# A change to a kernel

A Trainium2 kernel in raw Bass. Each change is traced through the code before it is run; then its result is given, and at the end why.

## The inputs

From the reference program:

~~~python
kernel_name = 'mk_vit_tower_d1_tok_img768_r4_f9da10'
~~~

The reference program's inputs, by name, type and shape:

~~~text
x: float32 [64, 3, 224, 224]
L0_tok_ln_gamma: float32 [3840]
L0_tok_ln_beta: float32 [3840]
L0_tok_W: float32 [192, 3840]
L0_tok_b: float32 [192]
L0_attn_w_qkv: float32 [192, 2304]
L0_attn_scale: float32 [12]
L0_attn_w_out: float32 [768, 192]
L0_attn_b_out: float32 [192]
L0_ffn_slot_params: float32 [192, 8, 4]
L0_ffn_scale: float32 []
L0_ffn_W_down: float32 [8, 192, 24]
L0_ffn_b_down: float32 [8, 24]
L0_ffn_W_up: float32 [8, 24, 192]
L0_ffn_b_up: float32 [8, 192]
~~~

## The kernel

This version passes the check below. Parts that the changes do not touch are left out, as marked.

~~~python
import concourse.bass as bass
from concourse import mybir
from concourse.alu_op_type import AluOpType as ALU
from contextlib import ExitStack
import numpy as np
F32 = mybir.dt.float32
BF16 = mybir.dt.bfloat16
ACT = mybir.ActivationFunctionType
AX = mybir.AxisListType
B, CH, IMG = 64, 3, 224
PATCH, HALF = 16, 8
GRID = IMG // PATCH
TOK = GRID * GRID
TC = TOK // 2
WIN = PATCH + 2 * HALF
NBLK = IMG // HALF
KWIN = CH * WIN
DIM, KC = 192, 96
PDIM = PATCH * PATCH * 5 * CH
HEADS, DH = 12, 64
PAIRS = HEADS // 2
INNER = HEADS * DH
KEEP = int(TOK * 0.75)
DROP = TOK - KEEP
ROUNDS = (DROP - 1) // 8
RC = TOK // DH
REST = TOK - RC * DH
RESTALL = REST * HEADS
NE, SLOTS = 8, 32
EP = SLOTS // NE
LN_EPS, L2_EPS = 1e-5, 1e-6
BIG = 1e30
SE_BIG = 16.0
LOWEST = -3.0e38
assert (DROP - 1) % 8 == 0
DUOS = [None]
for _pp in range(PAIRS // 2):
    DUOS += [((2 * _pp, 0), (2 * _pp, 1)), ((2 * _pp + 1, 0), (2 * _pp + 1, 1)), ((2 * _pp, 2), (2 * _pp + 1, 2))]
SLOTN = len(DUOS)
UNITS = 14
U_TX, U_QK, U_SE, U_SPREAD, U_V = 0, 1, 7, 8, 10
XDMAS = 4 * CH
def zero(n):
    return isinstance(n, int) and n == 0
def tower(nc, x, wcorner, wcenter, gcorner, gcenter, bcorner, bcenter, tok_b, count, wqkv, qscale, wout,
          attn_b, slotp, ffn_scale, wdown, bdown, wup, bup, emask, diag, ident, dupm, out):
    ctx = ExitStack()
    with ctx:
        def sb(name, shape, dt=F32):
            return ctx.enter_context(nc.sbuf_tensor(name, shape, dt))
        def ps(name, shape):
            return ctx.enter_context(nc.psum_tensor(name, shape, F32))
        def sem(name):
            return ctx.enter_context(nc.semaphore(name))
# ... lines 55 to 85 left out
        xw = sb("xw", [KWIN, GRID, IMG])
        xl = sb("xl", [KWIN, GRID, GRID, HALF])
        xr = sb("xr", [KWIN, GRID, GRID, HALF])
# ... lines 89 to 109 left out
        qT = sb("qT", [128, PAIRS, TOK])
        dstage = qT[:, 0:RC + 1, :]
        kT = [sb(f"kT{i}", [128, PAIRS, TOK]) for i in range(2)]
        qz = [sb(f"qz{i}", [128, PAIRS, RC, 2, DH]) for i in range(2)]
        ql = [sb(f"ql{i}", [128, PAIRS * (RESTALL + 2 * REST)]) for i in range(2)]
# ... lines 115 to 156 left out
        S = [ps(f"S{i}", [128, 512]) for i in range(2)]
        PTB = ps("PTB", [128, 512])
        AVB = ps("AVB", [128, 512])
        TOKB = ps("TOKB", [128, 512])
        PROJ = [ps(f"PROJ{i}", [128, 512]) for i in range(2)]
        MISC = ps("MISC", [128, 512])
# ... lines 163 to 166 left out
        x_in = sem("x_in")
        squared, q8_sums, sides = sem("squared"), sem("q8_sums"), sem("sides")
        sq_step = sem("sq_step")
        tok_mm, tok_stats, tok_rstd, tok_ys, tok_hraw, tok_h = (
            sem("tok_mm"), sem("tok_stats"), sem("tok_rstd"), sem("tok_ys"), sem("tok_hraw"), sem("tok_h"))
        pool_step = sem("pool_step")
        bn1_done, mv1_done, xn_ready = sem("bn1_done"), sem("mv1_done"), sem("xn_ready")
        proj_mm, proj_out = sem("proj_mm"), sem("proj_out")
        q_spread = sem("q_spread")
# ... lines 176 to 192 left out
        gates = sem("gates")
        def gate(eng):
            eng.sem_inc(gates, 1)
        block = ctx.enter_context(nc.Block())
        def images(eng, body):
            body(0, 0, True, False)
            with eng.Fori(1, B - 1, 2) as i:
                body(i, 1, False, False)
                body(i + 1, 0, False, False)
            body(B - 1, 1, False, True)
        def lagging(b, g):
            return (b, g - 2) if g >= 2 else (b - 1, SLOTN + g - 2)
        @block.sync
        def _(sp):
            sp.sem_inc(o_stored, 16)
            loads = [(w_tok[:, :, 0:DIM], wcorner), (g_corner[:], gcorner), (g_center[:], gcenter), (b_corner[:], bcorner),
                     (b_center[:], bcenter), (cnt[:], count), (tokb[:], tok_b), (w_qkv[:], wqkv),
                     (w_o[:], wout), (b_o[:], attn_b), (qs[:], qscale), (slot_w[:], slotp), (fscale[:], ffn_scale),
                     (w_dn[:], wdown), (b_dn[:], bdown), (w_up[:], wup), (b_up[:], bup), (e_mask[:], emask),
                     (dstage, diag), (idf[:], ident), (dup[:], dupm)]
            sp.wait_ge(init_pool, 1)
            for dst, src in loads:
                sp.dma_start(dst, src).then_inc(wload, 16)
            for c in range(CH):
                r = c * WIN + HALF
                sp.dma_start(w_center[r:r + PATCH], wcenter[c]).then_inc(wload, 16)
            def load(n):
                for c in range(CH):
                    r = c * WIN
                    inner = x[n, c, HALF:IMG - HALF, :].rearrange("(k j) w -> j k w", j=PATCH)
                    for dst, src in (
                        (xw[r:r + PATCH, 1:GRID, :], inner),
                        (xw[r + PATCH:r + WIN, 0:GRID - 1, :], inner),
                        (xw[r + HALF:r + PATCH, 0, :], x[n, c, 0:HALF, :]),
                        (xw[r + PATCH:r + PATCH + HALF, GRID - 1, :], x[n, c, IMG - HALF:IMG, :]),
                    ):
                        sp.dma_start(dst, src).then_inc(x_in, 16)
            def store(m):
                sp.wait_ge(o_ready, m + 1)
                sp.dma_start(out[m].rearrange("(i p) d -> p i d", i=2), o[:]).then_inc(o_stored, 16)
            load(0)
            sp.wait_ge(tok_mm, 1)
            sp.wait_ge(squared, 1)
            sp.wait_ge(sides, 1)
            load(1)
            def full(b, store_too):
                sp.wait_ge(tok_mm, b + 2)
                sp.wait_ge(squared, b + 2)
                sp.wait_ge(sides, b + 2)
                load(b + 2)
                if store_too:
                    store(b - 1)
            full(0, False)
            with sp.Fori(1, B - 3, 2) as i:
                full(i, True)
                full(i + 1, True)
            full(B - 3, True)
            store(B - 3)
            store(B - 2)
            store(B - 1)
            sp.wait_ge(o_stored, 16 * (B + 1))
        @block.tensor
        def _(pe):
            mm = nc.tensor.matmul
            def tok_part(n, ic, lo, hi):
                if lo == 0 and ic == 0:
                    pe.wait_ge(x_in, (n + 1) * 16 * XDMAS)
                    if not zero(n):
                        pe.wait_ge(tok_ys, n)
                h0, h1 = ic * (GRID // 2), (ic + 1) * (GRID // 2)
                if lo == 0 and ic == 0:
                    pe.wait_ge(sides, n + 1)
                for xo in range(lo, hi):
                    if xo < HALF:
# ... lines 267 to 272 left out
                if hi == WIN:
# ... lines 274 to 280 left out
                    if ic == 1:
                        last.then_inc(tok_mm, 1)
            def unit_bank(n, par, u):
                pe.wait_ge(proj_out, n * UNITS + u - 1) if not (zero(n) and u < 2) else None
                return PROJ[(par * UNITS + u) % 2]
            def turn_tokens(n, par):
# ... lines 287 to 292 left out
                last.then_inc(proj_mm, 1)
            def qk(n, par, p):
                bank = unit_bank(n, par, U_QK + p)
                pe.wait_ge(proj_out, n * UNITS + 1)
                for s in range(2):
                    for kc in range(2):
                        last = mm(bank[:, s * TOK:(s + 1) * TOK], w_qkv[:, kc, s * INNER + p * 128:s * INNER + (p + 1) * 128],
                                  xnT[:, kc, :], start=(kc == 0), stop=(kc == 1))
                last.then_inc(proj_mm, 1)
            def vv(n, par, u):
                bank = unit_bank(n, par, U_V + u)
                ic, hf = u // 2, u % 2
                for kc in range(2):
                    last = mm(bank[0:TC, 0:INNER // 2], xnT[:, kc, ic * TC:(ic + 1) * TC],
                              w_qkv[:, kc, 2 * INNER + hf * (INNER // 2):2 * INNER + (hf + 1) * (INNER // 2)],
                              start=(kc == 0), stop=(kc == 1))
                last.then_inc(proj_mm, 1)
            def mean_scores(n, par):
                bank = unit_bank(n, par, U_SE)
                pe.wait_ge(proj_out, n * UNITS + U_QK + PAIRS)
                for j, (lo, hi) in enumerate(((0, 128), (128, TOK))):
                    for p in range(PAIRS):
                        last = mm(bank[0:hi - lo, j * TOK:(j + 1) * TOK], qT[:, p, lo:hi], kT[par][:, p, :],
                                  start=(p == 0), stop=(p == PAIRS - 1))
                last.then_inc(proj_mm, 1)
            def spread_mean(n, par, u):
                bank = unit_bank(n, par, U_SPREAD + u)
                pe.wait_ge(proj_out, n * UNITS + U_SE + 1)
                for j in range(2):
                    c = 2 * u + j
                    g, d = (c // 2, c % 2) if c < RC else (1, 2)
                    k, cols = (128 if g == 0 else TOK - 128), (128 if c < RC else RESTALL)
                    o_ap = bank[0:cols, j * TOK:(j + 1) * TOK]
                    mm(o_ap, dup[0:k, d, 0:cols], se_nat[0:k, g, :], start=True, stop=False)
                    last = mm(o_ap, id_se[:, 0:cols], diag_b[:, c, :], start=False, stop=True)
                last.then_inc(proj_mm, 1)
            def scores(b, par, g):
                if g == 0:
                    pe.wait_ge(q_spread, 2 * b + 2)
                if not (zero(b) and g < 2):
                    pe.wait_ge(x_copied, b * SLOTN + g - 1)
                if g == 0:
                    o_ap = s_view[0][0:RESTALL, 0, :]
                    for p in range(PAIRS):
                        mm(o_ap, ql[par][:, p * RESTALL:(p + 1) * RESTALL], kT[par][:, p, :], start=(p == 0), stop=False)
# ... lines 338 to 343 left out
                last.then_inc(scored, 1)
            def turn_probs(b, g):
                if not (zero(b) and g == 0):
                    pe.wait_ge(p_copied, b * SLOTN + g)
                pe.wait_ge(normed, b * SLOTN + g + 1)
                gate(pe)
                for jc in range(2):
                    for j in range(1 if g == 0 else 2):
                        n_ = RESTALL if g == 0 else 128
                        last = nc.tensor.transpose(PTB[0:TC, jc * 256 + j * 128:jc * 256 + j * 128 + n_],
                                                   z[g % 2][0:n_, j, jc * TC:(jc + 1) * TC], idf[0:n_, 0:n_])
                last.then_inc(p_turned, 1)
            def attend(b, par, pp):
                if not (zero(b) and pp == 0):
                    pe.wait_ge(av_out, b * 3 + pp)
                pe.wait_ge(p_copied, b * SLOTN + 3 * pp + 4)
                if pp == 0:
                    pe.wait_ge(proj_out, b * UNITS + UNITS)
                for j in range(2):
                    for hh in range(2):
                        hd = 4 * pp + 2 * j + hh
                        for jc in range(2):
                            last = mm(AVB[DH * hh:DH * hh + DH, j * TOK:(j + 1) * TOK], v[par][:, jc, hd * DH:(hd + 1) * DH],
                                      pT[:, jc, hd, :], start=(jc == 0), stop=(jc == 1))
                last.then_inc(av_mm, 1)
            def out_proj(m):
                pe.wait_ge(av_out, m * 3 + 3)
                pe.wait_ge(misc_free, m + 1)
                for ic in range(2):
                    for p in range(PAIRS):
                        last = mm(MISC[0:TC, ic * DIM:(ic + 1) * DIM], oT[:, p, ic * TC:(ic + 1) * TC], w_o[:, p, :],
                                  start=(p == 0), stop=(p == PAIRS - 1))
                last.then_inc(out_mm, 1)
            def turn_xf(m):
                pe.wait_ge(h2_done, m + 1)
                pe.wait_ge(xf_ready, m + 1)
                for kc in range(2):
                    for ic in range(2):
                        last = nc.tensor.transpose(MISC[0:KC, kc * TOK + ic * TC:kc * TOK + (ic + 1) * TC],
                                                   xf[:, ic, kc * KC:(kc + 1) * KC], idf[0:TC, 0:TC])
                last.then_inc(xf_turned, 1)
            def slot_logits(m):
                pe.wait_ge(xf_copied, m + 1)
                for ic in range(2):
                    for kc in range(2):
                        mm(MISC[0:TC, ic * SLOTS:(ic + 1) * SLOTS], xfT[:, kc, ic * TC:(ic + 1) * TC], slot_w[:, kc, :],
                           start=(kc == 0), stop=(kc == 1))
                for kc in range(2):
                    last = mm(MISC[0:SLOTS, 2 * SLOTS:2 * SLOTS + TOK], slot_w[:, kc, :], xfT[:, kc, :],
                              start=(kc == 0), stop=(kc == 1))
                last.then_inc(logits, 1)
            def turn_cd(m):
                pe.wait_ge(sm_done, m + 1)
                for ic in range(2):
                    nc.tensor.transpose(MISC[0:SLOTS, ic * TC:(ic + 1) * TC], c_e[:, ic, :], idf[0:TC, 0:TC])
                for ic in range(2):
                    last = nc.tensor.transpose(MISC[0:TC, TOK + ic * SLOTS:TOK + (ic + 1) * SLOTS],
                                               d_e[:, ic * TC:(ic + 1) * TC], idf[0:SLOTS, 0:SLOTS])
                last.then_inc(cd_turned, 1)
            def mix(m):
                pe.wait_ge(cd_copied, m + 1)
                for kc in range(2):
                    for ic in range(2):
                        last = mm(MISC[0:KC, kc * SLOTS:(kc + 1) * SLOTS], xf[:, ic, kc * KC:(kc + 1) * KC], dT[:, ic, :],
                                  start=(ic == 0), stop=(ic == 1))
                last.then_inc(mixed, 1)
            def down(m):
                pe.wait_ge(mixed_out, m + 1)
                for gc in range(2):
                    for kc in range(2):
                        last = mm(MISC[0:KC, gc * SLOTS:(gc + 1) * SLOTS], w_dn[:, kc, gc * KC:(gc + 1) * KC], xt[:, kc, :],
                                  start=(kc == 0), stop=(kc == 1))
                last.then_inc(down_mm, 1)
            def up(m):
                pe.wait_ge(masked, m + 1)
                for gc in range(2):
                    last = mm(MISC[0:SLOTS, 0:DIM], hm[:, gc * SLOTS:(gc + 1) * SLOTS], w_up[:, gc, :],
                              start=(gc == 0), stop=(gc == 1))
                last.then_inc(up_mm, 1)
            def combine(m):
                pe.wait_ge(up_out, m + 1)
                for ic in range(2):
                    last = mm(MISC[0:TC, ic * DIM:(ic + 1) * DIM], cT[:, ic * TC:(ic + 1) * TC], yt[:],
                              start=True, stop=True)
                last.then_inc(y_mm, 1)
            def tokens(n, part):
                if part == 0:
                    tok_part(n, 0, 0, 22)
                elif part == 1:
                    tok_part(n, 0, 22, WIN)
                    tok_part(n, 1, 0, 12)
                elif part == 2:
                    tok_part(n, 1, 12, 22)
                else:
                    tok_part(n, 1, 22, WIN)
            def body(b, par, first, last):
                n, m, npar = b + 1, b - 1, 1 - par
                work_a = {
                    0: [lambda: tokens(n, 0)],
                    1: [lambda: tokens(n, 1)],
                    2: [lambda: tokens(n, 2)],
                    5: [lambda: turn_tokens(n, npar)],
                    6: [lambda: qk(n, npar, 1), lambda: qk(n, npar, 2)],
                    7: [lambda: qk(n, npar, 4), lambda: qk(n, npar, 5), lambda: mean_scores(n, npar)],
                    8: [lambda: spread_mean(n, npar, 0), lambda: spread_mean(n, npar, 1), lambda: vv(n, npar, 0)],
                    9: [lambda: vv(n, npar, 1), lambda: vv(n, npar, 2), lambda: vv(n, npar, 3)],
                }
                work_b = {
                    2: [lambda: tokens(n, 3)],
                    5: [lambda: qk(n, npar, 0)],
                    6: [lambda: qk(n, npar, 3)],
                }
                post_a = {2: [lambda: attend(m, npar, 2), lambda: out_proj(m)], 4: [lambda: slot_logits(m)],
                          6: [lambda: mix(m)], 8: [lambda: up(m)]}
                post_b = {3: [lambda: turn_xf(m)], 5: [lambda: turn_cd(m)], 6: [lambda: down(m)], 9: [lambda: combine(m)]}
                own_a = {6: [lambda: attend(b, par, 0)], 9: [lambda: attend(b, par, 1)]}
                for g in range(SLOTN):
                    scores(b, par, g)
                    todo = [] if first else post_a.get(g, [])
                    todo = todo + own_a.get(g, []) + ([] if last else work_a.get(g, []))
                    for f in todo:
                        f()
                    if not (first and g < 2):
                        turn_probs(*lagging(b, g))
                    todo = ([] if last else work_b.get(g, [])) + ([] if first else post_b.get(g, []))
                    for f in todo:
                        f()
            pe.wait_ge(init_dve, 1)
            for xo in range(WIN):
# ... lines 473 to 489 left out
            spread_mean(0, 0, 0)
            spread_mean(0, 0, 1)
            for u in range(4):
                vv(0, 0, u)
            images(pe, body)
            e = B - 1
            turn_probs(e, SLOTN - 2)
            turn_probs(e, SLOTN - 1)
            attend(e, 1, 2)
            for f in (out_proj, turn_xf, slot_logits, turn_cd, mix, down, up, combine):
                f(e)
        @block.scalar
        def _(act):
            A = nc.scalar.activation
            def square(n):
                act.wait_ge(x_in, (n + 1) * 16 * XDMAS)
                if not zero(n):
                    act.wait_ge(q8_sums, n)
                A(xq[:].rearrange("p a b -> p (a b)"), xw[:].rearrange("p a b -> p (a b)"), ACT.Square).then_inc(squared, 1)
            def take_stats(n):
                act.wait_ge(tok_mm, n + 1)
                nc.scalar.copy(st[:], tok_view[:, :, DIM:DIM + 2]).then_inc(tok_stats, 1)
            def take_tokens(n):
                act.wait_ge(tok_rstd, n + 1)
                for ic in range(2):
                    last = nc.scalar.mul(ys[:, ic, :], tok_view[:, ic, 0:DIM], t_rstd[:, ic:ic + 1])
                last.then_inc(tok_ys, 1)
            def take_unit(n, par, u):
                act.wait_ge(proj_mm, n * UNITS + u + 1)
                bank = PROJ[(par * UNITS + u) % 2]
                if u == U_TX:
# ... lines 521 to 533 left out
                else:
                    nc.scalar.copy(se[par][:, 2, :], bank[:, 0:TOK])
                    last = nc.scalar.copy(se[par][0:RESTALL, RC, :], bank[0:RESTALL, TOK:2 * TOK])
                last.then_inc(proj_out, 1)
            def copy_scores(b, g):
                act.wait_ge(scored, b * SLOTN + g + 1)
                if not (zero(b) and g < 2):
                    act.wait_ge(selected, b * SLOTN + g - 1)
                if g == 0:
                    nc.scalar.copy(sc[0][0:RESTALL, 0, :], s_view[0][0:RESTALL, 0, :])
# ... lines 544 to 548 left out
            def exps(b, g):
                act.wait_ge(negmax, b * SLOTN + g + 1)
                rows = RESTALL if g == 0 else 128
                for j in range(1 if g == 0 else 2):
                    last = A(z[g % 2][0:rows, j, :], z[g % 2][0:rows, j, :], ACT.Exp, bias=nmx[g % 2][0:rows, j:j + 1],
                             accum_out=rs[g % 2][0:rows, j:j + 1])
                last.then_inc(exped, 1)
            def copy_probs(b, g):
# ... lines 557 to 571 left out
                last.then_inc(p_copied, 1)
            def take_av(b, pp):
                act.wait_ge(av_mm, b * 3 + pp + 1)
                nc.scalar.copy(oT[:, 2 * pp:2 * pp + 2, :].rearrange("p a b -> p (a b)"), AVB[:, 0:2 * TOK]).then_inc(av_out, 1)
            def take_xf(m):
                act.wait_ge(xf_turned, m + 1)
                nc.scalar.copy(xfT[:].rearrange("p a b -> p (a b)"), MISC[0:KC, 0:2 * TOK]).then_inc(xf_copied, 1)
            def slot_exps(m):
                act.wait_ge(lg_shift, m + 1)
                A(c_e[:].rearrange("p a b -> p (a b)"), c_lg[:].rearrange("p a b -> p (a b)"), ACT.Exp)
                A(d_e[:], MISC[0:SLOTS, 2 * SLOTS:2 * SLOTS + TOK], ACT.Exp, bias=d_nm[:, 0:1],
                  accum_out=d_s[:, 0:1]).then_inc(lg_exp, 1)
            def take_cd(m):
                act.wait_ge(cd_turned, m + 1)
                nc.scalar.copy(cT[:], MISC[0:SLOTS, 0:TOK])
                nc.scalar.copy(dT[:].rearrange("p a b -> p (a b)"), MISC[0:TC, TOK:TOK + 2 * SLOTS]).then_inc(cd_copied, 1)
            def take_mixed(m):
                act.wait_ge(mixed, m + 1)
                nc.scalar.copy(xt[:].rearrange("p a b -> p (a b)"), MISC[0:KC, 0:2 * SLOTS]).then_inc(mixed_out, 1)
            def gelu(m):
                act.wait_ge(down_mm, m + 1)
                for gc in range(2):
                    last = A(hg[:, gc * SLOTS:(gc + 1) * SLOTS], MISC[0:KC, gc * SLOTS:(gc + 1) * SLOTS], ACT.Gelu,
                             bias=b_dn[:, gc:gc + 1])
                last.then_inc(gelued, 1)
            def body(b, par, first, last):
                n, m, npar = b + 1, b - 1, 1 - par
                units = lambda *us: [lambda u=u: take_unit(n, npar, u) for u in us]
                work_a = {0: [lambda: square(n)], 5: units(U_TX), 6: units(U_QK + 1, U_QK + 2),
                          7: units(U_QK + 4, U_QK + 5, U_SE), 8: units(U_SPREAD, U_SPREAD + 1, U_V),
                          9: units(U_V + 1, U_V + 2, U_V + 3)}
                work_b = {2: [lambda: take_stats(n), lambda: take_tokens(n)], 5: units(U_QK), 6: units(U_QK + 3)}
                post_a = {2: [lambda: take_av(m, 2)], 6: [lambda: take_mixed(m)]}
                post_b = {3: [lambda: take_xf(m)], 4: [lambda: slot_exps(m)], 5: [lambda: take_cd(m)], 6: [lambda: gelu(m)]}
                own_a = {6: [lambda: take_av(b, 0)], 9: [lambda: take_av(b, 1)]}
                for g in range(SLOTN):
                    copy_scores(b, g)
                    todo = [] if first else post_a.get(g, [])
                    todo = todo + own_a.get(g, []) + ([] if last else work_a.get(g, []))
                    for f in todo:
                        f()
                    if not (first and g < 2):
                        exps(*lagging(b, g))
                        copy_probs(*lagging(b, g))
                    todo = ([] if last else work_b.get(g, [])) + ([] if first else post_b.get(g, []))
                    for f in todo:
                        f()
            act.wait_ge(init_dve, 3)
            square(0)
            take_stats(0)
            take_tokens(0)
            for u in range(UNITS):
                take_unit(0, 0, u)
            images(act, body)
            e = B - 1
            for g in (SLOTN - 2, SLOTN - 1):
                exps(e, g)
                copy_probs(e, g)
            take_av(e, 2)
            for f in (take_xf, slot_exps, take_cd, take_mixed, gelu):
                f(e)
        @block.gpsimd
        def _(pool):
            P = nc.gpsimd
# ... lines 636 to 654 left out
                t = slot_w[:, kc, :].rearrange("k (n p) -> k n p", n=NE)
                last = P.tensor_tensor(t, t, slot_f[:, kc * EP:(kc + 1) * EP].unsqueeze(1).broadcast_to([KC, NE, EP]), ALU.mult)
            last.then_inc(init_pool, 1)
            def step(ins, k):
                ins.then_inc(pool_step, 1)
                pool.wait_ge(pool_step, k)
            def side_blocks(n):
                pool.wait_ge(x_in, (n + 1) * 16 * XDMAS)
                if not zero(n):
                    pool.wait_ge(tok_mm, n)
                gate(pool)
                blocks = xw[:].rearrange("k a (w t r) -> k a w t r", t=2, r=HALF)
                for h0 in range(0, GRID, GRID // 2):
                    rows = slice(h0, h0 + GRID // 2)
                    P.tensor_copy(xl[:, rows, 1:GRID, :], blocks[:, rows, 0:GRID - 1, 1, :])
                    last = P.tensor_copy(xr[:, rows, 0:GRID - 1, :], blocks[:, rows, 1:GRID, 0, :])
                last.then_inc(sides, 1)
            def sums(n):
                pool.wait_ge(squared, n + 1)
                P.tensor_tensor(xq[:, :, 0:4], xq[:, :, 0:4], xq[:, :, 4:8], ALU.add).then_inc(sq_step, 1)
                pool.wait_ge(sq_step, 2 * n + 1)
                P.tensor_tensor(xq[:, :, 0:2], xq[:, :, 0:2], xq[:, :, 2:4], ALU.add).then_inc(sq_step, 1)
                pool.wait_ge(sq_step, 2 * n + 2)
                if not zero(n):
                    pool.wait_ge(tok_mm, n)
                halves = xq[:].rearrange("k (a w t) r -> k a w t r", a=GRID, t=2)
                P.tensor_tensor(q8[:], xq[:, :, 0].rearrange("k (a b) -> k a b", a=GRID),
                                xq[:, :, 1].rearrange("k (a b) -> k a b", a=GRID), ALU.add)
                P.tensor_tensor(q8l[:, :, 1:GRID], halves[:, :, 0:GRID - 1, 1, 0], halves[:, :, 0:GRID - 1, 1, 1], ALU.add)
                P.tensor_tensor(q8r[:, :, 0:GRID - 1], halves[:, :, 1:GRID, 0, 0], halves[:, :, 1:GRID, 0, 1],
                                ALU.add).then_inc(q8_sums, 1)
            def patch_stats(n):
                pool.wait_ge(tok_stats, n + 1)
                mean, sq = st[:, :, 0], st[:, :, 1]
                step(P.tensor_tensor(t_a[:], mean, mean, ALU.mult), 1)
                step(P.tensor_tensor(t_a[:], sq, t_a[:], ALU.subtract), 2)
                step(P.tensor_scalar(t_a[:], t_a[:], 0.0, LN_EPS, ALU.max, ALU.add), 3)
                step(P.tensor_tensor(t_rstd[:], t_a[:], mhalf[0:TC, 0:2], ALU.pow), 4)
                step(P.tensor_scalar(t_b[:], mean, -1.0, None, ALU.mult), 5)
                P.tensor_tensor(t_nmr[:], t_b[:], t_rstd[:], ALU.mult).then_inc(tok_rstd, 1)
                pool.sem_clear(pool_step)
            def add_bias(n):
                pool.wait_ge(tok_hraw, n + 1)
                P.tensor_tensor(h[:], h[:], bvec[:], ALU.add).then_inc(tok_h, 1)
            def norm1(n, par):
                pool.wait_ge(mv1_done, n + 1)
                gate(pool)
                step(P.tensor_scalar(l_a[:], mv1[:, :, 1], LN_EPS, None, ALU.add), 1)
                step(P.tensor_tensor(l_rstd[:], l_a[:], mhalf[0:TC, 0:2], ALU.pow), 2)
                step(P.tensor_scalar(l_nm[:], mv1[:, :, 0], -1.0, None, ALU.mult), 3)
                step(P.tensor_tensor(l_nb[:], l_nm[:], l_rstd[:], ALU.mult), 4)
                for ic in range(2):
                    P.tensor_scalar(xn[:, ic, :], h[:, ic, :], l_rstd[:, ic:ic + 1], l_nb[:, ic:ic + 1], ALU.mult, ALU.add)
                P.tensor_tensor(hb[par][:], h[:], b_o[:], ALU.add).then_inc(xn_ready, 1)
                pool.sem_clear(pool_step)
            def spread_q(n, par):
                pool.wait_ge(proj_out, n * UNITS + U_QK + PAIRS)
                gate(pool)
                for s in range(2):
                    rows = slice(s * DH, (s + 1) * DH)
                    P.tensor_copy(qz[par][rows, :, :, s, :], qT[rows, :, 0:RC * DH].rearrange("p a (c r) -> p a c r", c=RC))
                    last = P.tensor_copy(ql[par][rows, :].rearrange("p (a r) -> p a r", a=PAIRS)[:, :, s * REST:(s + 1) * REST],
                                         qT[rows, :, RC * DH:TOK])
                    last.then_inc(q_spread, 1)
                    pool.wait_ge(q_spread, 2 * n + s + 1)
                    gate(pool)
            def add_mean(b, par, g):
                pool.wait_ge(x_copied, b * SLOTN + g + 1)
                if g == 0:
                    pool.wait_ge(proj_out, b * UNITS + UNITS)
                    t = xs[0][0:RESTALL, 0, :]
                    ins = P.tensor_tensor(t, t, se[par][0:RESTALL, RC, :], ALU.add)
                else:
                    (p, c), (p2, c2) = DUOS[g]
                    m_ = se[par][:, 0:2, :] if p == p2 else se[par][:, c:c + 1, :].broadcast_to([128, 2, TOK])
                    ins = P.tensor_tensor(xs[g % 2][:], xs[g % 2][:], m_, ALU.add)
                ins.then_inc(x_summed, 1)
            def normalise(b, g):
                pool.wait_ge(inverted, b * SLOTN + g + 1)
                gate(pool)
                rows = RESTALL if g == 0 else 128
                for j in range(1 if g == 0 else 2):
                    t = z[g % 2][0:rows, j, :]
                    last = P.tensor_scalar(t, t, rv[g % 2][0:rows, j:j + 1], 1.0, ALU.mult, ALU.mult)
                last.then_inc(normed, 1)
            def norm2(m):
                pool.wait_ge(mv2_done, m + 1)
                gate(pool)
# ... lines 743 to 756 left out
                pool.sem_clear(pool_step)
            def mask(m):
                pool.wait_ge(gelued, m + 1)
                P.tensor_tensor(hm[:], hg[:], e_mask[:], ALU.mult).then_inc(masked, 1)
            def body(b, par, first, last):
                n, m, npar = b + 1, b - 1, 1 - par
                work_a = {0: [lambda: side_blocks(n), lambda: sums(n)], 9: [lambda: spread_q(n, npar)]}
                work_b = {2: [lambda: patch_stats(n)], 3: [lambda: add_bias(n)], 4: [lambda: norm1(n, npar)]}
                post_b = {3: [lambda: norm2(m)], 6: [lambda: mask(m)]}
                for g in range(SLOTN):
                    add_mean(b, par, g)
                    for f in ([] if last else work_a.get(g, [])):
                        f()
                    if not (first and g < 2):
                        normalise(*lagging(b, g))
                    todo = ([] if first else post_b.get(g, [])) + ([] if last else work_b.get(g, []))
                    for f in todo:
                        f()
            side_blocks(0)
            sums(0)
            patch_stats(0)
            pool.wait_ge(init_dve, 4)
            add_bias(0)
            norm1(0, 0)
            spread_q(0, 0)
            images(pool, body)
            e = B - 1
            normalise(e, SLOTN - 2)
            normalise(e, SLOTN - 1)
            norm2(e)
            mask(e)
        @block.vector
        def _(dve):
            V = nc.vector
# ... lines 791 to 815 left out
            V.tensor_copy(wsum[:], TOKB[0:TC, 0:DIM]).then_inc(init_dve, 1)
            def centre(n):
                if zero(n):
                    dve.wait_ge(init_dve, 4)
                dve.wait_ge(tok_ys, n + 1)
                for ic in range(2):
                    last = stt(out=h[:, ic, :], in0=wsum[:], scalar=t_nmr[:, ic:ic + 1], in1=ys[:, ic, :],
                               op0=ALU.mult, op1=ALU.add)
                last.then_inc(tok_hraw, 1)
            def stats1(n):
                dve.wait_ge(tok_h, n + 1)
                for ic in range(2):
                    last = V.bn_stats(bn1[:, ic, :], h[:, ic, :])
                last.then_inc(bn1_done, 1)
                dve.wait_ge(bn1_done, n + 1)
                gate(dve)
                for ic in range(2):
                    last = V.bn_aggr(mv1[:, ic, :], bn1[:, ic, :])
                last.then_inc(mv1_done, 1)
# ... lines 835 to 847 left out
            def slot_max(m):
                dve.wait_ge(logits, m + 1)
                lg = MISC[0:TC, 0:2 * SLOTS].rearrange("p (i s) -> p i s", i=2)
                V.tensor_reduce(out=d_nm[:], in_=MISC[0:SLOTS, 2 * SLOTS:2 * SLOTS + TOK], axis=AX.X, op=ALU.max, negate=True)
                V.tensor_reduce(out=c_mx[:], in_=lg, axis=AX.X, op=ALU.max).then_inc(lg_max, 1)
                dve.wait_ge(lg_max, m + 1)
                V.tensor_tensor(c_lg[:], lg, c_mx[:].unsqueeze(2).broadcast_to([TC, 2, SLOTS]), ALU.subtract).then_inc(lg_shift, 1)
            def slot_norm(m):
                dve.wait_ge(lg_exp, m + 1)
                V.reciprocal(d_r[:], d_s[:])
                V.tensor_reduce(out=c_s[:], in_=c_e[:], axis=AX.X, op=ALU.add).then_inc(sm_sum, 1)
                dve.wait_ge(sm_sum, m + 1)
                V.reciprocal(c_r[:], c_s[:]).then_inc(sm_inv, 1)
                dve.wait_ge(sm_inv, m + 1)
                V.tensor_scalar(d_e[:], d_e[:], d_r[:, 0:1], None, ALU.mult)
                V.tensor_tensor(c_e[:], c_e[:], c_r[:].unsqueeze(2).broadcast_to([TC, 2, SLOTS]), ALU.mult).then_inc(sm_done, 1)
            def up_bias(m):
                dve.wait_ge(up_mm, m + 1)
                V.tensor_tensor(yt[:], MISC[0:SLOTS, 0:DIM], b_up[:], ALU.add).then_inc(up_out, 1)
            def final(m):
                dve.wait_ge(y_mm, m + 1)
                dve.wait_ge(o_stored, (m + 1) * 16)
                V.tensor_tensor(o[:], MISC[0:TC, 0:2 * DIM].rearrange("p (i d) -> p i d", i=2), h2[:],
                                ALU.add).then_inc(o_ready, 1)
                dve.wait_ge(o_ready, m + 1)
                dve.sem_inc(misc_free, 1)
            def invert(b, g):
                dve.wait_ge(exped, b * SLOTN + g + 1)
                rows, cols = (RESTALL, 1) if g == 0 else (128, 2)
                V.reciprocal(rv[g % 2][0:rows, 0:cols], rs[g % 2][0:rows, 0:cols]).then_inc(inverted, 1)
            def select(b, g, mid_work):
                tiles = 1 if g == 0 else 2
# ... lines 880 to 882 left out
                def after(j):
                    need = done - tiles + 1
                    if need > 0:
                        dve.wait_ge(chain, need)
                dve.wait_ge(x_copied, b * SLOTN + g + 1)
                gate(dve)
                for r in range(ROUNDS):
                    for j in range(tiles):
                        after(j)
                        V.max(m8[0:rows, j, :], work[0:rows, j, :]).then_inc(chain, 1)
                        done += 1
                    for j in range(tiles):
                        after(j)
                        V.match_replace(out=work[0:rows, j, :], in_to_replace=m8[0:rows, j, :],
                                        in_values=work[0:rows, j, :], imm_value=-BIG).then_inc(chain, 1)
                        done += 1
                    if r == 0:
                        if not (zero(b) and g == 0):
                            invert(*((b, g - 1) if g else (b - 1, SLOTN - 1)))
                    if r == 2:
                        for f in mid_work:
                            f()
                dve.wait_ge(x_summed, b * SLOTN + g + 1)
                if not (zero(b) and g < 2):
                    dve.wait_ge(p_turned, b * SLOTN + g - 1)
                gate(dve)
                for j in range(tiles):
                    after(j)
                    V.tensor_tensor_reduce(out=z[g % 2][0:rows, j, :], in0=work[0:rows, j, :], in1=xs[g % 2][0:rows, j, :],
                                           scale=1.0, scalar=LOWEST, op0=ALU.add, op1=ALU.max,
                                           accum_out=mx[g % 2][0:rows, j:j + 1]).then_inc(chain, 1)
                    done += 1
                dve.wait_ge(chain, done)
                dve.sem_clear(chain)
                dve.sem_inc(selected, 1)
                V.tensor_scalar(nmx[g % 2][0:rows, 0:tiles], mx[g % 2][0:rows, 0:tiles], -1.0, None, ALU.mult).then_inc(negmax, 1)
            def body(b, par, first, last):
                n, m, npar = b + 1, b - 1, 1 - par
                mid_a = {3: [lambda: centre(n)]}
                end_a = {3: [lambda: stats1(n)]}
                mid_p = {2: [lambda: residual(m, npar)], 4: [lambda: slot_norm(m)]}
                end_p = {3: [lambda: slot_max(m)], 7: [lambda: up_bias(m)], 9: [lambda: final(m)]}
                for g in range(SLOTN):
                    select(b, g, ([] if first else mid_p.get(g, [])) + ([] if last else mid_a.get(g, [])))
                    for f in ([] if last else end_a.get(g, [])) + ([] if first else end_p.get(g, [])):
                        f()
            centre(0)
            stats1(0)
# ... lines 931 to 944 left out
        rows = [np.concatenate([t[:, :, :, corner[(i, j)]] for j in range(2)], axis=2) for i in range(2)]
        return np.concatenate(rows, axis=1), t[:, :, :, 0]
# ... lines 947 to 987 left out
def kernel(**inputs):
# ... lines 989 to 992 left out
    aps = {k: nc.dram_tensor(f"in_{k}", t.shape, mybir.dt.from_np(t.dtype), kind="ExternalInput").ap() for k, t in arrays.items()}
    out = nc.dram_tensor("out_tokens", (B, TOK, DIM), F32, kind="ExternalOutput").ap()
# ... lines 995 to 998 left out
~~~

## The check

Each version is built for the chip and then run in the instruction-level simulator with its race detector on. The run must end, and the outputs must be finite and agree with the reference within bounds. A version can fail by a data race, a semaphore race, a deadlock, NaN or inf, wrong values, a read of memory that it has not written, or a refusal by the build. The simulator fills memory that was never written with NaN and refuses most reads of bytes that still belong to an earlier tile. The race detector takes semaphore waits and drains, with what follows from them, as order. Queue order serves between TensorE's matmuls and transposes, except in the row-tile case below; on another engine it does not order a compute instruction's write after an earlier compute instruction's read, whatever the distance. It also counts as data races, when nothing orders them, two engines on one PSUM bank and 32-partition quadrant, reads included; two matmuls from different row tiles of one tiling mode into one bank and quadrant; and two Pool instructions in which different Q7 cores both read or both write the same 16 partitions, the cores being counted from each operand's start partition. A wait on an engine's compute instruction covers its earlier compute instructions. Most reads of SBUF or PSUM bytes last written under another tensor's name are refused, padding included.

## Change 1, to the kernel above

~~~diff
--- before.py
+++ after.py
@@ -40,6 +40,7 @@
 UNITS = 14
 U_TX, U_QK, U_SE, U_SPREAD, U_V = 0, 1, 7, 8, 10
 XDMAS = 4 * CH
+QDMAS = 2 * (PAIRS + 1)
 def zero(n):
     return isinstance(n, int) and n == 0
 def tower(nc, x, wcorner, wcenter, gcorner, gcenter, bcorner, bcenter, tok_b, count, wqkv, qscale, wout,
@@ -201,7 +202,7 @@
                 body(i + 1, 0, False, False)
             body(B - 1, 1, False, True)
         def lagging(b, g):
-            return (b, g - 2) if g >= 2 else (b - 1, SLOTN + g - 2)
+            return (b, g - 1) if g >= 1 else (b - 1, SLOTN - 1)
         @block.sync
         def _(sp):
             sp.sem_inc(o_stored, 16)
@@ -230,23 +231,34 @@
             def store(m):
                 sp.wait_ge(o_ready, m + 1)
                 sp.dma_start(out[m].rearrange("(i p) d -> p i d", i=2), o[:]).then_inc(o_stored, 16)
+            def spread_q(n, par):
+                sp.wait_ge(proj_out, n * UNITS + U_QK + PAIRS)
+                for s in range(2):
+                    rows = slice(s * DH, (s + 1) * DH)
+                    for p in range(PAIRS):
+                        sp.dma_start(qz[par][rows, p, :, s, :], qT[rows, p, 0:RC * DH].rearrange("k (c r) -> k c r", c=RC)).then_inc(q_spread, 16)
+                    sp.dma_start(ql[par][rows, :].rearrange("p (a r) -> p a r", a=PAIRS)[:, :, s * REST:(s + 1) * REST],
+                                 qT[rows, :, RC * DH:TOK]).then_inc(q_spread, 16)
             load(0)
+            spread_q(0, 0)
             sp.wait_ge(tok_mm, 1)
             sp.wait_ge(squared, 1)
             sp.wait_ge(sides, 1)
             load(1)
-            def full(b, store_too):
+            def full(b, par, store_too):
                 sp.wait_ge(tok_mm, b + 2)
                 sp.wait_ge(squared, b + 2)
                 sp.wait_ge(sides, b + 2)
                 load(b + 2)
+                spread_q(b + 1, 1 - par)
                 if store_too:
                     store(b - 1)
-            full(0, False)
+            full(0, 0, False)
             with sp.Fori(1, B - 3, 2) as i:
-                full(i, True)
-                full(i + 1, True)
-            full(B - 3, True)
+                full(i, 1, True)
+                full(i + 1, 0, True)
+            full(B - 3, 1, True)
+            spread_q(B - 1, 1)
             store(B - 3)
             store(B - 2)
             store(B - 1)
@@ -328,7 +340,7 @@
                 last.then_inc(proj_mm, 1)
             def scores(b, par, g):
                 if g == 0:
-                    pe.wait_ge(q_spread, 2 * b + 2)
+                    pe.wait_ge(q_spread, (b + 1) * 16 * QDMAS)
                 if not (zero(b) and g < 2):
                     pe.wait_ge(x_copied, b * SLOTN + g - 1)
                 if g == 0:
@@ -428,42 +440,42 @@
                 last.then_inc(y_mm, 1)
             def tokens(n, part):
                 if part == 0:
-                    tok_part(n, 0, 0, 22)
+                    tok_part(n, 0, 0, 18)
                 elif part == 1:
-                    tok_part(n, 0, 22, WIN)
-                    tok_part(n, 1, 0, 12)
+                    tok_part(n, 0, 18, WIN)
                 elif part == 2:
-                    tok_part(n, 1, 12, 22)
+                    tok_part(n, 1, 0, 16)
                 else:
-                    tok_part(n, 1, 22, WIN)
+                    tok_part(n, 1, 16, WIN)
             def body(b, par, first, last):
                 n, m, npar = b + 1, b - 1, 1 - par
                 work_a = {
                     0: [lambda: tokens(n, 0)],
                     1: [lambda: tokens(n, 1)],
                     2: [lambda: tokens(n, 2)],
+                    3: [lambda: tokens(n, 3)],
                     5: [lambda: turn_tokens(n, npar)],
-                    6: [lambda: qk(n, npar, 1), lambda: qk(n, npar, 2)],
-                    7: [lambda: qk(n, npar, 4), lambda: qk(n, npar, 5), lambda: mean_scores(n, npar)],
-                    8: [lambda: spread_mean(n, npar, 0), lambda: spread_mean(n, npar, 1), lambda: vv(n, npar, 0)],
-                    9: [lambda: vv(n, npar, 1), lambda: vv(n, npar, 2), lambda: vv(n, npar, 3)],
+                    6: [lambda: qk(n, npar, 2), lambda: qk(n, npar, 3)],
+                    7: [lambda: mean_scores(n, npar)],
+                    8: [lambda: spread_mean(n, npar, 0), lambda: spread_mean(n, npar, 1)],
+                    9: [lambda: vv(n, npar, 2), lambda: vv(n, npar, 3)],
                 }
                 work_b = {
-                    2: [lambda: tokens(n, 3)],
-                    5: [lambda: qk(n, npar, 0)],
-                    6: [lambda: qk(n, npar, 3)],
+                    5: [lambda: qk(n, npar, 0), lambda: qk(n, npar, 1)],
+                    6: [lambda: qk(n, npar, 4), lambda: qk(n, npar, 5)],
+                    8: [lambda: vv(n, npar, 0), lambda: vv(n, npar, 1)],
                 }
-                post_a = {2: [lambda: attend(m, npar, 2), lambda: out_proj(m)], 4: [lambda: slot_logits(m)],
-                          6: [lambda: mix(m)], 8: [lambda: up(m)]}
-                post_b = {3: [lambda: turn_xf(m)], 5: [lambda: turn_cd(m)], 6: [lambda: down(m)], 9: [lambda: combine(m)]}
-                own_a = {6: [lambda: attend(b, par, 0)], 9: [lambda: attend(b, par, 1)]}
+                post_a = {1: [lambda: attend(m, npar, 2)], 3: [lambda: turn_xf(m)], 5: [lambda: mix(m)]}
+                post_b = {1: [lambda: out_proj(m)], 3: [lambda: slot_logits(m)], 4: [lambda: turn_cd(m)],
+                          5: [lambda: down(m)], 6: [lambda: up(m)], 7: [lambda: combine(m)]}
+                own_a = {5: [lambda: attend(b, par, 0)], 8: [lambda: attend(b, par, 1)]}
                 for g in range(SLOTN):
                     scores(b, par, g)
                     todo = [] if first else post_a.get(g, [])
                     todo = todo + own_a.get(g, []) + ([] if last else work_a.get(g, []))
                     for f in todo:
                         f()
-                    if not (first and g < 2):
+                    if not (first and g < 1):
                         turn_probs(*lagging(b, g))
                     todo = ([] if last else work_b.get(g, [])) + ([] if first else post_b.get(g, []))
                     for f in todo:
@@ -493,7 +505,6 @@
                 vv(0, 0, u)
             images(pe, body)
             e = B - 1
-            turn_probs(e, SLOTN - 2)
             turn_probs(e, SLOTN - 1)
             attend(e, 1, 2)
             for f in (out_proj, turn_xf, slot_logits, turn_cd, mix, down, up, combine):
@@ -501,6 +512,13 @@
         @block.scalar
         def _(act):
             A = nc.scalar.activation
+            def side_blocks(n):
+                act.wait_ge(x_in, (n + 1) * 16 * XDMAS)
+                if not zero(n):
+                    act.wait_ge(tok_mm, n)
+                blocks = xw[:].rearrange("k a (w t r) -> k a w t r", t=2, r=HALF)
+                nc.scalar.copy(xl[:, :, 1:GRID, :], blocks[:, :, 0:GRID - 1, 1, :])
+                nc.scalar.copy(xr[:, :, 0:GRID - 1, :], blocks[:, :, 1:GRID, 0, :]).then_inc(sides, 1)
             def square(n):
                 act.wait_ge(x_in, (n + 1) * 16 * XDMAS)
                 if not zero(n):
@@ -597,26 +615,28 @@
             def body(b, par, first, last):
                 n, m, npar = b + 1, b - 1, 1 - par
                 units = lambda *us: [lambda u=u: take_unit(n, npar, u) for u in us]
-                work_a = {0: [lambda: square(n)], 5: units(U_TX), 6: units(U_QK + 1, U_QK + 2),
-                          7: units(U_QK + 4, U_QK + 5, U_SE), 8: units(U_SPREAD, U_SPREAD + 1, U_V),
-                          9: units(U_V + 1, U_V + 2, U_V + 3)}
-                work_b = {2: [lambda: take_stats(n), lambda: take_tokens(n)], 5: units(U_QK), 6: units(U_QK + 3)}
-                post_a = {2: [lambda: take_av(m, 2)], 6: [lambda: take_mixed(m)]}
-                post_b = {3: [lambda: take_xf(m)], 4: [lambda: slot_exps(m)], 5: [lambda: take_cd(m)], 6: [lambda: gelu(m)]}
-                own_a = {6: [lambda: take_av(b, 0)], 9: [lambda: take_av(b, 1)]}
+                work_a = {0: [lambda: side_blocks(n), lambda: square(n)], 5: units(U_TX), 6: units(U_QK + 2, U_QK + 3), 7: units(U_SE),
+                          8: units(U_SPREAD, U_SPREAD + 1), 9: units(U_V + 2, U_V + 3)}
+                work_b = {3: [lambda: take_stats(n), lambda: take_tokens(n)], 5: units(U_QK, U_QK + 1),
+                          6: units(U_QK + 4, U_QK + 5), 8: units(U_V, U_V + 1)}
+                post_a = {1: [lambda: take_av(m, 2)], 3: [lambda: take_xf(m)], 4: [lambda: slot_exps(m)], 5: [lambda: take_mixed(m)]}
+                post_b = {4: [lambda: take_cd(m)], 5: [lambda: gelu(m)]}
+                own_a = {5: [lambda: take_av(b, 0)], 8: [lambda: take_av(b, 1)]}
                 for g in range(SLOTN):
                     copy_scores(b, g)
+                    if not (first and g < 1):
+                        exps(*lagging(b, g))
                     todo = [] if first else post_a.get(g, [])
                     todo = todo + own_a.get(g, []) + ([] if last else work_a.get(g, []))
                     for f in todo:
                         f()
-                    if not (first and g < 2):
-                        exps(*lagging(b, g))
+                    if not (first and g < 1):
                         copy_probs(*lagging(b, g))
                     todo = ([] if last else work_b.get(g, [])) + ([] if first else post_b.get(g, []))
                     for f in todo:
                         f()
             act.wait_ge(init_dve, 3)
+            side_blocks(0)
             square(0)
             take_stats(0)
             take_tokens(0)
@@ -624,9 +644,8 @@
                 take_unit(0, 0, u)
             images(act, body)
             e = B - 1
-            for g in (SLOTN - 2, SLOTN - 1):
-                exps(e, g)
-                copy_probs(e, g)
+            exps(e, SLOTN - 1)
+            copy_probs(e, SLOTN - 1)
             take_av(e, 2)
             for f in (take_xf, slot_exps, take_cd, take_mixed, gelu):
                 f(e)
@@ -658,23 +677,13 @@
             def step(ins, k):
                 ins.then_inc(pool_step, 1)
                 pool.wait_ge(pool_step, k)
-            def side_blocks(n):
-                pool.wait_ge(x_in, (n + 1) * 16 * XDMAS)
-                if not zero(n):
-                    pool.wait_ge(tok_mm, n)
-                gate(pool)
-                blocks = xw[:].rearrange("k a (w t r) -> k a w t r", t=2, r=HALF)
-                for h0 in range(0, GRID, GRID // 2):
-                    rows = slice(h0, h0 + GRID // 2)
-                    P.tensor_copy(xl[:, rows, 1:GRID, :], blocks[:, rows, 0:GRID - 1, 1, :])
-                    last = P.tensor_copy(xr[:, rows, 0:GRID - 1, :], blocks[:, rows, 1:GRID, 0, :])
-                last.then_inc(sides, 1)
             def sums(n):
                 pool.wait_ge(squared, n + 1)
                 P.tensor_tensor(xq[:, :, 0:4], xq[:, :, 0:4], xq[:, :, 4:8], ALU.add).then_inc(sq_step, 1)
                 pool.wait_ge(sq_step, 2 * n + 1)
                 P.tensor_tensor(xq[:, :, 0:2], xq[:, :, 0:2], xq[:, :, 2:4], ALU.add).then_inc(sq_step, 1)
                 pool.wait_ge(sq_step, 2 * n + 2)
+            def sums_end(n):
                 if not zero(n):
                     pool.wait_ge(tok_mm, n)
                 halves = xq[:].rearrange("k (a w t) r -> k a w t r", a=GRID, t=2)
@@ -707,17 +716,6 @@
                     P.tensor_scalar(xn[:, ic, :], h[:, ic, :], l_rstd[:, ic:ic + 1], l_nb[:, ic:ic + 1], ALU.mult, ALU.add)
                 P.tensor_tensor(hb[par][:], h[:], b_o[:], ALU.add).then_inc(xn_ready, 1)
                 pool.sem_clear(pool_step)
-            def spread_q(n, par):
-                pool.wait_ge(proj_out, n * UNITS + U_QK + PAIRS)
-                gate(pool)
-                for s in range(2):
-                    rows = slice(s * DH, (s + 1) * DH)
-                    P.tensor_copy(qz[par][rows, :, :, s, :], qT[rows, :, 0:RC * DH].rearrange("p a (c r) -> p a c r", c=RC))
-                    last = P.tensor_copy(ql[par][rows, :].rearrange("p (a r) -> p a r", a=PAIRS)[:, :, s * REST:(s + 1) * REST],
-                                         qT[rows, :, RC * DH:TOK])
-                    last.then_inc(q_spread, 1)
-                    pool.wait_ge(q_spread, 2 * n + s + 1)
-                    gate(pool)
             def add_mean(b, par, g):
                 pool.wait_ge(x_copied, b * SLOTN + g + 1)
                 if g == 0:
@@ -760,28 +758,27 @@
                 P.tensor_tensor(hm[:], hg[:], e_mask[:], ALU.mult).then_inc(masked, 1)
             def body(b, par, first, last):
                 n, m, npar = b + 1, b - 1, 1 - par
-                work_a = {0: [lambda: side_blocks(n), lambda: sums(n)], 9: [lambda: spread_q(n, npar)]}
-                work_b = {2: [lambda: patch_stats(n)], 3: [lambda: add_bias(n)], 4: [lambda: norm1(n, npar)]}
-                post_b = {3: [lambda: norm2(m)], 6: [lambda: mask(m)]}
+                work_a = {5: [lambda: norm1(n, npar)]}
+                work_b = {0: [lambda: sums(n)], 1: [lambda: sums_end(n)], 3: [lambda: patch_stats(n)], 4: [lambda: add_bias(n)]}
+                post_a = {6: [lambda: mask(m)]}
+                post_b = {2: [lambda: norm2(m)]}
                 for g in range(SLOTN):
                     add_mean(b, par, g)
-                    for f in ([] if last else work_a.get(g, [])):
+                    for f in ([] if first else post_a.get(g, [])) + ([] if last else work_a.get(g, [])):
                         f()
-                    if not (first and g < 2):
+                    if not (first and g < 1):
                         normalise(*lagging(b, g))
                     todo = ([] if first else post_b.get(g, [])) + ([] if last else work_b.get(g, []))
                     for f in todo:
                         f()
-            side_blocks(0)
             sums(0)
+            sums_end(0)
             patch_stats(0)
             pool.wait_ge(init_dve, 4)
             add_bias(0)
             norm1(0, 0)
-            spread_q(0, 0)
             images(pool, body)
             e = B - 1
-            normalise(e, SLOTN - 2)
             normalise(e, SLOTN - 1)
             norm2(e)
             mask(e)
@@ -896,10 +893,10 @@
                         V.match_replace(out=work[0:rows, j, :], in_to_replace=m8[0:rows, j, :],
                                         in_values=work[0:rows, j, :], imm_value=-BIG).then_inc(chain, 1)
                         done += 1
-                    if r == 0:
+                    if r == 1:
                         if not (zero(b) and g == 0):
                             invert(*((b, g - 1) if g else (b - 1, SLOTN - 1)))
-                    if r == 2:
+                    if r == 3:
                         for f in mid_work:
                             f()
                 dve.wait_ge(x_summed, b * SLOTN + g + 1)
@@ -920,8 +917,8 @@
                 n, m, npar = b + 1, b - 1, 1 - par
                 mid_a = {3: [lambda: centre(n)]}
                 end_a = {3: [lambda: stats1(n)]}
-                mid_p = {2: [lambda: residual(m, npar)], 4: [lambda: slot_norm(m)]}
-                end_p = {3: [lambda: slot_max(m)], 7: [lambda: up_bias(m)], 9: [lambda: final(m)]}
+                mid_p = {1: [lambda: residual(m, npar)], 3: [lambda: slot_norm(m)]}
+                end_p = {2: [lambda: slot_max(m)], 5: [lambda: up_bias(m)], 7: [lambda: final(m)]}
                 for g in range(SLOTN):
                     select(b, g, ([] if first else mid_p.get(g, [])) + ([] if last else mid_a.get(g, [])))
                     for f in ([] if last else end_a.get(g, [])) + ([] if first else end_p.get(g, [])):
~~~

### Trace

1. Hunks in order:
- `QDMAS = 2 * (PAIRS + 1)` = 14.
- `lagging` goes from two slots back to one.
- SP gains `spread_q` as DMAs (`qT` to `qz`/`ql`, semaphore `q_spread`), and `full` takes `par`.
- PE: `scores` waits `(b + 1) * 16 * QDMAS`; token parts are split 18/WIN/16/WIN; the work tables are rearranged; one tail `turn_probs` is dropped.
- ACT gains `side_blocks` (`xw` to `xl`/`xr`, `sides`), `exps` moves ahead of the work list, and the tables change.
- Pool loses `side_blocks` and `spread_q`, `sums` splits off `sums_end`, and the tables change.
- DVE: `invert` moves to r == 1, mid work to r == 3; `mid_p` becomes 1 and 3, `end_p` becomes 2, 5, 7.

2. `spread_q` counts. Per image there are 2 × (6 + 1) = 14 DMAs of 16, so 224. `scores(0)` waits 224, `scores(1)` 448, `scores(63)` 14336. Could increments of image n+1 fill the wait for n? SP waits `proj_out` at n*14+7, so image n+1's DMAs follow PE's `qk(n+1, ...)`, which PE issues after `scores(n, par, 0)` passed its own wait. The total is therefore complete before the next batch starts; the Trainium skill's DMA page says that only the full count means that all data landed, and the full count is what is awaited.

3. WAR on `qT`: ACT rewrites it for n+1 only after `proj_mm` from `qk(n+1)`, which follows the `q_spread` wait on PE. WAR on `qz[par]`: its former reader is `scores(n-2)`, earlier on PE than the matmul behind `proj_out`. Zero padding of `qz`/`ql`: the setup writer is in left-out lines, but `proj_out` for image 0 sits behind `pool.wait_ge(init_dve, 4)` and the Pool queue, and SP waits `init_pool`. Operands: `[64, 3, 64]` on both sides, and `[64, 6, 4]` on both sides for `ql`; dim 0 alone carries partitions, as DMA needs.

4. SP order. `spread_q(0, 0)` needs only `load(0)`. `full(0)`: `load(2)`, then `spread_q(1, 1)` waits `proj_out` 21 (body 0, slot 6). The Fori covers 1..60, then `full(61, 1, True)` does `load(63)`, `spread_q(62, 0)`, `store(60)`, and afterwards `spread_q(63, 1)`. `final(61)` in body 62 needs `o_stored` 62*16, met by `store(60)`. No stall here.

5. ACT `side_blocks(n)` waits `x_in` and `tok_mm` n, so the earlier readers of `xl`/`xr` are done. PE waits `sides` n+1 in slot 0, and ACT delivers it in slot 0 after `copy_scores` and `exps(b-1, 9)`, neither of which needs PE's later work. `square(n)` waits `q8_sums` n, given by `sums_end(n-1)` in the previous body.

6. `sums_end(n)` runs in Pool slot 1 after `normalise(b, 0)`. PE's wait on `q8_sums` is in left-out lines of `tok_part`. If it is in the `hi == WIN` part, slot 1 of PE waits on Pool, which needs `inverted(b, 0)` from DVE `select(b, 1)`, r == 1, which needs `scores(b, 1)`, already issued. That case is free; nothing is claimed about the unseen line.

7. Attention with lag 1. `turn_probs(b, g-1)` on PE slot g waits `normed`; Pool waits `inverted`; DVE gives it inside `select(b, g, ...)`:
`invert(*((b, g - 1) if g else (b - 1, SLOTN - 1)))`. So PE slot g cannot pass `turn_probs` until DVE has entered slot g and reached r == 1. This is the new constraint to test against every blocking wait that DVE meets before slot g. `z[g % 2]`: `select(g)` waits `p_turned` b*10+g-1, so `turn_probs(g-2)` is done. `pT` rest columns: `copy_probs(b, 0)` follows `take_av(m, 2)` on ACT slot 1, so `attend(m, 2)` has finished reading.

8. DVE slot 1: `residual(m, npar)` at r == 3 depends on `out_proj(m)`, PE `post_b[1]`, after `turn_probs(b, 0)`. That needs `invert(b, 0)`, at r == 1 of the same select, so before the block. `attend(m, 2)` in PE `post_a[1]` needs `copy_probs(m, 9)` from ACT slot 0. This closes.

9. DVE slot 2, end: `end_p = {2: [lambda: slot_max(m)], ...}`. `slot_max` begins with `dve.wait_ge(logits, m + 1)`. Which PE place increments `logits`? Only `slot_logits(m)`, now in `post_b = {..., 3: [lambda: slot_logits(m)], ...}`. PE slot 3 runs in this order: `scores(b, par, 3)`; `turn_xf(m)`; `tokens(n, 3)`; `turn_probs(*lagging(b, 3))` = `turn_probs(b, 2)`; then `post_b`, that is `slot_logits(m)`.

10. Does `turn_probs(b, 2)` need DVE past slot 2? It does `pe.wait_ge(normed, b * SLOTN + g + 1)` with g = 2. With b = 1 that is 13. Before slot 3 of body 1, `normalise` has completed image 0's ten and (1, 0), (1, 1): 12. The thirteenth is `normalise(1, 2)` in Pool slot 3, waiting `inverted` 13. `invert(1, 2)` is called only inside `select(1, 3, ...)`. DVE enters that after `slot_max(0)` returns. `slot_max(0)` waits `logits` 1.

The cycle is: DVE `slot_max(0)` → PE `slot_logits(0)` → PE `turn_probs(1, 2)` → Pool `normalise(1, 2)` → DVE `invert(1, 2)` → DVE `slot_max(0)`.

11. Could another increment free it? The epilogue's `slot_logits(e)` is after `images`. The call of `invert` in `select` is the only one inside the bodies; DVE's tail (left out) comes after them. Lines 880 to 882 inside `select` set `rows`, `work` and `done` before the rounds of the slot itself, so they cannot come before the end of slot 2. In `body(0, 0, True, False)` `first` skips `end_p`, so image 0 passes and the first stop is in body 1, the first Fori trip.

In the old tables `slot_max` ended slot 3 and `slot_logits` was `post_a[4]`, ahead of `turn_probs` in that slot, which itself was two slots back; that shape had no cycle.

12. The other DVE ends, briefly. `slot_norm` at r == 3 of slot 3 waits `lg_exp` from ACT `post_a[4]`. `slot_exps(m)` there sits behind `copy_scores(4)`, which waits `selected` b*10+3, that is `select(b, 2)`, and behind `exps(b, 3)`, which waits `negmax` of (b, 3), produced at the end of `select(b, 3)`, after `slot_norm`. This is a second cycle: DVE slot 3 mid work waits ACT slot 4, which waits for the end of DVE slot 3. `up_bias` at the end of slot 5 waits `up_mm` from PE `post_b[6]`, behind `turn_probs(b, 5)`, which needs `invert(b, 5)` in DVE slot 6: a third of the same kind. `final` at the end of slot 7 waits `combine`, `post_b[7]`, behind `turn_probs(b, 6)`, whose `invert(b, 6)` is in slot 7; that one closes.

13. Races met earlier: the moved reads of body 0 (steps 2 to 5) are ordered by named waits, and no illegal operand was found. The cycle of step 9 holds on every schedule, since each link is program order on one engine or a semaphore with one source. Forecast: the run stops in body 1, with DVE waiting on `logits`.

Verdict before the run: it deadlocks (chance of passing: 4 in 100).

### Result

The version deadlocked.

~~~text
DeadlockException: Deadlock detected!
simulate(): machine quiescent with 9 timeline(s) still parked — deadlock:
  Core 0: PL waits for DVE, DVE waits for PL.
  The program has branches, so an instruction said to be still to come may never run.
  Core 0: PL is stuck at I-2967 (EventSemaphore, just before kernel.py:736): inverted (Sem130) is 3 and must be >= 4. DVE I-3730 (Reciprocal, kernel.py:874) would add 1, but comes 14 instructions after I-3707, where DVE is stuck; 36 more instructions would add to it.
  Core 0: DVE is stuck at I-3707 (BNStats, kernel.py:825): tok_h (Sem115) is 1 and must be >= 2. PL I-2971 (TensorTensor, kernel.py:707) would add 1, but comes 3 instructions after I-2967, where PL is stuck; 2 more instructions would add to it.
  Core 0: SP is stuck at I-136 (DMACopy, kernel.py:239): proj_out (Sem121) is 14 and must be >= 21. ACT I-2150 (TensorCopy, kernel.py:539) would add 1, but comes 8 instructions after I-2138, where ACT is stuck; 41 more instructions would add to it.
  Core 0: PE is stuck at I-732 (EventSemaphore, just before kernel.py:365): normed (Sem131) is 3 and must be >= 4. PL I-2969 (TensorScalarPtr, kernel.py:736) would add 1, but comes 2 instructions after I-2967, where PL is stuck; 36 more instructions would add to it.
  Core 0: ACT is stuck at I-2138 (TensorCopy, kernel.py:589): p_turned (Sem132) is 3 and m
~~~

## Trying a fix

Pool stands in `normalise(0, 3)`, slot 4: `inverted` is 3 and must reach 4. That count comes from `invert(0, 3)`, which DVE calls only in `select(0, 4, ...)`. DVE stands in `stats1(1)` at the end of slot 3, with `tok_h` 1 of 2. `add_bias(1)` would supply it, but `work_b` entry 4 follows that `normalise`. The new `lagging` and `work_b = {... 4: [lambda: add_bias(n)]}` against the old `end_a = {3: ...}` set it off. SP and PE only follow; ACT's line is cut at `p_turned`. `stats1` must follow `invert(b, 3)` yet precede `norm1` in Pool slot 5: the end of slot 4. The same slip makes the cycles of steps 9, 10 and 12: `slot_max` belongs at the end of 3, `slot_norm` inside 4, `up_bias` at the end of 6. Moving the DVE entries keeps all the other tables.

~~~diff
--- before.py
+++ after.py
@@ -917,7 +917,7 @@
                 n, m, npar = b + 1, b - 1, 1 - par
                 mid_a = {3: [lambda: centre(n)]}
-                end_a = {3: [lambda: stats1(n)]}
-                mid_p = {1: [lambda: residual(m, npar)], 3: [lambda: slot_norm(m)]}
-                end_p = {2: [lambda: slot_max(m)], 5: [lambda: up_bias(m)], 7: [lambda: final(m)]}
+                end_a = {4: [lambda: stats1(n)]}
+                mid_p = {1: [lambda: residual(m, npar)], 4: [lambda: slot_norm(m)]}
+                end_p = {3: [lambda: slot_max(m)], 6: [lambda: up_bias(m)], 7: [lambda: final(m)]}
                 for g in range(SLOTN):
                     select(b, g, ([] if first else mid_p.get(g, [])) + ([] if last else mid_a.get(g, [])))
~~~

Each moved wait now follows the `invert`, or for `slot_norm` the `negmax`, that releases its producer. `slot_logits` in PE slot 3 feeds `slot_max`; ACT slot 4 runs `slot_exps` after `negmax` of slot 3; `slot_norm` releases `turn_cd`; `up` in slot 6 precedes `up_bias`, and `combine` precedes `final` in slot 7. `norm1` still finds `mv1_done` before `normalise(b, 4)`. No count changes. A race in the DMA spread of q, or a wait in left-out lines, could have been hidden, but a pass is likely. Chance of passing: 80 in 100.

The patched version passed the check.

The pass confirms that the one edit frees the reported cycle and meets no other; it was not run on a chip. It cures the fault and adds no wait. It gives up part of the change: `slot_max` and `slot_norm` return to their old slots (`slot_norm` at r == 3, where it was at r == 2), and `stats1` runs a slot later than before. `up_bias` stays one slot earlier than it was. No run tested the `mid_p` and `end_p` moves alone.

## Why change 1 failed

A wait on one engine, inside a slot or at its end, must be met by work that does not stand behind output which that same engine gives only after the wait.

In the kernel before the change, the lag was two and `add_bias` was in Pool slot 3, after `normalise(b, 1)`, whose inversion lies in `select(b, 2)`, so `stats1` at the end of slot 3 was fed.

The rule comes from the code: these are real semaphore waits in program order, so a chip would hang too (not run).

The trace in hindsight. The cause named is not the one reported. Steps 7 and 9 to 11 found the right mechanism, but of DVE's waits the trace tested only those for the previous image (`mid_p` and `end_p`), never those of `mid_a` and `end_a`; the fault is in `end_a`. Step 11 is false where it says "image 0 passes and the first stop is in body 1": `first` skips `end_p`, yet `end_a` still runs `stats1(1)` in body 0. Step 13's forecast, "the run stops in body 1, with DVE waiting on `logits`", is false in both parts: the stop is in body 0, and DVE waits on `tok_h`. Step 11 also guessed at the contents of left-out lines.

The further cycles of steps 9 to 12 hold in the printed code but were not reached by the failing run. The patched version has none of them: `slot_max` ends slot 3, `slot_norm` sits inside slot 4 and `up_bias` ends slot 6.

To carry over. When a software-pipeline lag shrinks so that one engine's step waits on another engine's same-numbered slot, check each wait of that other engine, in the middle of a slot or at its end, first image included, for a producer queued behind a step that needs that engine's later output.
